# A change to a kernel

A Trainium2 kernel in Tile for eight cores. Each change is traced through the code before it is run; then its result is given, and at the end why.

## The inputs

From the reference program:

~~~python
kernel_name = 'mk_adj_resnorm_d1_adj_r2_7b90ea'
_drawn_inputs = setup_float32
def setup_float32(seed: int=0):
    np.random.seed(seed)
    _w = jnp.asarray
    def _rec_inputs():
        import jax
        import jax.numpy as jnp
        _gk = jax.random.key(0)
        x = -0.000929 + 1 * jax.random.normal(jax.random.fold_in(_gk, 1), (1354, 256), jnp.float32)
        _w = (1.0 + jnp.arange(1354, dtype=jnp.float32)) ** (-0.5)
        _w = _w / _w.mean()
        _pij = jnp.clip(0.0118168 * _w[:, None] * _w[None, :], 0.0, 1.0)
        _a = jax.random.uniform(jax.random.fold_in(_gk, 2), (1354, 1354)) < _pij
        _af = _a.astype(jnp.float32)
        _af = _af * jax.random.uniform(jax.random.fold_in(_gk, 3), (1354, 1354), jnp.float32, 0.05, 5.22011)
        adj = _af
        return (x, adj)
    x, adj = _rec_inputs()
    def _L0_gnn_setup():
        import jax, jax.numpy as jnp
        import numpy as np
        N = 1024
        HID = 256
        H = 8
        key = jax.random.key(0)
        ks = jax.random.split(key, 8)
        x = jax.random.normal(ks[0], (N, HID), dtype=jnp.float32)
        sp = jax.random.normal(ks[1], (N, N), dtype=jnp.float32)
        zero_mask = jax.random.uniform(ks[2], (N, N)) < 0.2
        spatial_encoding = jnp.where(zero_mask, 0.0, sp)
        edge_encoding = jax.random.normal(ks[3], (N, N), dtype=jnp.float32)
        s = 1.0 / np.sqrt(HID)
        Wq = jax.random.normal(ks[4], (HID, HID * H), dtype=jnp.float32) * s
        Wk = jax.random.normal(ks[5], (HID, HID * H), dtype=jnp.float32) * s
        Wv = jax.random.normal(ks[6], (HID, HID * H), dtype=jnp.float32) * s
        Wout = jax.random.normal(ks[7], (HID * H, HID), dtype=jnp.float32) * (1.0 / np.sqrt(HID * H))
        return {'x': x, 'spatial_encoding': spatial_encoding, 'edge_encoding': edge_encoding, 'Wq': Wq, 'Wk': Wk, 'Wv': Wv, 'Wout': Wout}
    _L0_gnn_all = _L0_gnn_setup()
    _L0_gnn_in = {k: v for k, v in _L0_gnn_all.items() if k in ('Wq', 'Wk', 'Wv', 'Wout')}
    del _L0_gnn_all
    return {'x': x, 'adj': adj, 'L0_gnn_Wq': _L0_gnn_in['Wq'], 'L0_gnn_Wk': _L0_gnn_in['Wk'], 'L0_gnn_Wv': _L0_gnn_in['Wv'], 'L0_gnn_Wout': _L0_gnn_in['Wout']}
def setup_float32(seed=0):
    import zlib
    import numpy as np
    out = dict(_drawn_inputs(seed))
    spreads = {}
    factors = {}
    for name, (base, spread) in spreads.items():
        noise = np.random.default_rng([zlib.crc32(name.encode()), seed]).standard_normal(out[name].shape)
        drawn = base * np.exp(spread * noise) if base else spread * noise
        out[name] = jnp.asarray(drawn.astype(out[name].dtype))
    for name, factor in factors.items():
        out[name] = (out[name] * factor).astype(out[name].dtype)
    return out
def setup_inputs():
    return {k: jnp.asarray(v).astype(jnp.bfloat16) for k, v in setup_float32(0).items()}
~~~

## The kernel

This version passes the check below.

~~~python
import concourse.bass as bass
from concourse import mybir
BF = mybir.dt.bfloat16
F32 = mybir.dt.float32
I32 = mybir.dt.int32
ALU = mybir.AluOpType
ACT = mybir.ActivationFunctionType
AX = mybir.AxisListType
ET = mybir.EngineType
N, D, H = 1354, 256, 8
GROUPS = [list(range(8))]
KP = [128] * 10 + [75]
ADJ_MAX, RL_MIN, RL_MAX = 20.0, 1e-30, 1e8
VAL_MAX = 1e5
B = 8
CHUNKS = [
    dict(nq=256, q0=0, piece=0, sub=0, group=0, t0=0),
    dict(nq=256, q0=256, piece=1, sub=0, group=0, t0=2),
    dict(nq=256, q0=512, piece=2, sub=0, group=1, t0=0),
    dict(nq=256, q0=768, piece=2, sub=1, group=2, t0=0),
    dict(nq=256, q0=1024, piece=3, sub=0, group=3, t0=0),
    dict(nq=74, q0=1280, piece=4, sub=0, group=4, t0=0),
]
OUT_GROUPS = [
    dict(nt=4, q0=0, tq=128),
    dict(nt=2, q0=512, tq=128),
    dict(nt=2, q0=768, tq=128),
    dict(nt=2, q0=1024, tq=128),
    dict(nt=1, q0=1280, tq=74),
]
POOL_SUMS = 1
LAST = 4
PIECES = [(1, 32), (1, 32), (2, 32), (1, 32), (1, 11)]
def input_shard_spec():
    return {"L0_gnn_Wout": (("core_a", "core_b", "hbm"), None)}
def kernel(tc, ins, outs):
    nc = tc.nc
    x, adj = ins["x"], ins["adj"]
    w_in = {n[1]: ins["L0_gnn_W" + n[1]] for n in ("Wq", "Wk", "Wv")}
    wout = ins["L0_gnn_Wout"]
    out = outs[0]
    with (
        tc.manual_schedule(engines={ET.PE, ET.DVE, ET.Activation, ET.Pool, ET.SP}),
        tc.sbuf_pool(name="const", bufs=1) as cp,
        tc.sbuf_pool(name="work", bufs=3) as wp,
        tc.sbuf_pool(name="prob", bufs=6) as pp,
        tc.psum_pool(name="ps_s", bufs=3) as pss,
    ):
        every_e = [cp.tile([128, 8, a, 11, w], BF, name=f"every_e{i}") for i, (a, w) in enumerate(PIECES)]
        mine_e = [cp.tile([128, a, 11, w], BF, name=f"mine_e{i}") for i, (a, w) in enumerate(PIECES)]
        send_o = [cp.tile([128, g["nt"], D], BF, name=f"send_o{i}") for i, g in enumerate(OUT_GROUPS[:LAST])]
        send_l = cp.tile([80, D], BF, name="send_l")
        recv_l = [cp.tile([128, D], BF, name=f"recv_l{t}") for t in range(5)]
        send_f = cp.tile([128, 1], F32, name="send_f")
        recv_f = cp.tile([128, 8], F32, name="recv_f")
        send_x = cp.tile([128, 11, D], BF, name="send_x")
        recv_x = cp.tile([128, 8, 11, D], BF, name="recv_x")
        recv_o = [recv_x[0:16 * g["nt"], i, 0:8, :] if i < POOL_SUMS else recv_x[:, i, 0:g["nt"], :]
                  for i, g in enumerate(OUT_GROUPS[:LAST])]
        every_y = [cp.tile([64, 8, D], BF, name=f"every_y{i}") for i in range(LAST)]
        y_sb = [cp.tile([128, D], BF, name=f"y{i}") for i in range(LAST + 1)]
        shared = [t[:] for t in every_e + recv_l + [recv_f, recv_x] + every_y]
        wt = {nm: cp.tile([128, 2, 2048], BF, name="w" + nm) for nm in "kqv"}
        wo = cp.tile([128, 2, D], BF, name="wo")
        def load_w(nm, p):
            nc.sync.dma_start(out=wt[nm][:, :, 512 * p:512 * (p + 1)],
                              in_=w_in[nm][:, 512 * p:512 * (p + 1)].rearrange("(k p) c -> p k c", p=128))
        warm = cp.tile([128, 512], BF, name="warm")
        nc.gpsimd.memset(warm[:], 0.0)
        load_w("k", 0)
        load_w("k", 1)
        pid = nc.partition_id()
        n0 = pid * 169 + pid // 4
        x_r = cp.tile([85, 2, D], BF, name="x_r")
        nc.scalar.dma_start(out=x_r[:], in_=x[bass.ds(n0, 170), :].rearrange("(a p) f -> p a f", a=2))
        nc.scalar.preload_act_table_set("natural_log_exp_and_others")
        adj_a = cp.tile([128, 1408], BF, name="adj_a")
        adj_c = cp.tile([64, 1408], BF, name="adj_c")
        load_w("k", 2)
        load_w("k", 3)
        for p in range(4):
            load_w("v", p)
        for a in range(4):
            nc.sync.dma_start(out=adj_a[32 * a:32 * a + 32, 0:N], in_=adj[bass.ds(pid * 32 + 256 * a, 32), :])
        nc.sync.dma_start(out=wo[:], in_=wout[:, :].rearrange("(k p) c -> p k c", p=128))
        for p in range(4):
            load_w("q", p)
        nc.sync.dma_start(out=adj_c[0:32, 0:N], in_=adj[bass.ds(pid * 32 + 1024, 32), :])
        nc.sync.dma_start(out=adj_c[32:43, 0:N], in_=adj[bass.ds(pid * 9 + 1280, 11), :])
        off = nc.s_assert_within(B - (pid % 4) * 2, 2, 8, skip_runtime_bounds_check_because="8 - 2 (pid % 4)")
        ident = cp.tile([128, 128], BF, name="ident")
        nc.gpsimd.memset(ident[:], 0.0)
        nc.gpsimd.affine_select(out=ident[:], in_=ident[:], compare_op=ALU.not_equal, fill=1.0,
                                base=0, pattern=[[-1, 128]], channel_multiplier=1)
        nc.gpsimd.memset(adj_a[:, N:1408], 0.0)
        nc.gpsimd.memset(adj_c[:, N:1408], 0.0)
        eps = cp.tile([128, 1], F32, name="eps")
        nc.gpsimd.memset(eps[:], 1e-5)
        minus_half = cp.tile([128, 1], F32, name="minus_half")
        nc.gpsimd.memset(minus_half[:], -0.5)
        tr = {nm: cp.tile([128, 2, 1376], BF, name="t" + nm) for nm in "kqv"}
        vp = cp.tile([128, 11, 258], BF, name="vp")
        for nm in "kq":
            nc.gpsimd.memset(tr[nm][:, :, 1360:1376], 0.0)
        nc.gpsimd.memset(vp[:, :, 256:258], 1.0)
        nc.gpsimd.memset(vp[:, 10, 0:256], 0.0)
        pick = cp.tile([128, 16], BF, name="pick")
        nc.gpsimd.memset(pick[:], 0.0)
        for r in range(8):
            nc.gpsimd.affine_select(out=pick[:], in_=pick[:], compare_op=ALU.not_equal, fill=1.0, base=-16 * r,
                                    pattern=[[-1, 16]], channel_multiplier=1)
        sel = cp.tile([128, 5, 128], BF, name="sel")
        nc.gpsimd.memset(sel[:], 0.0)
        for j in range(5):
            nc.gpsimd.tensor_copy(out=sel[:, j, 16 * j:16 * j + 16], in_=pick[:])
        x_own = [cp.tile([64, 1, D], BF, name="x_own0"), cp.tile([32, 3, D], BF, name="x_own1")]
        for j in range(2):
            nc.sync.dma_start(out=x_own[0][32 * j:32 * j + 32, 0, :], in_=x[bass.ds(pid * 32 + 256 * j, 32), :])
        nc.sync.dma_start(out=x_own[1][:], in_=x[512:1280, :].rearrange("(u r) f -> r u f", u=3)[bass.ds(pid * 32, 32)])
        x_last = cp.tile([74, D], BF, name="x_last")
        nc.gpsimd.memset(send_l[64:80], 0.0)
        ones = cp.tile([128, 1], F32, name="ones")
        nc.gpsimd.memset(ones[:], 1.0)
        nc.sync.dma_start(out=x_last[:, 0:D], in_=x[1280:1354, :])
        with tc.collective(replica_groups=GROUPS, shared_outs=shared, sems=15) as cc:
            sems = cc.sems
            SEM_E, SEM_A, SEM_Y, SEM_L, SEM_FLAG, SEM_SLOW = (0, 1, 8, 2, 2), (3, 4, 5, 6), (7, 7, 13, 9), (10, 10, 10, 11, 12), 13, 14
            waiting = {}
            def gather(dst, src, sem, pattern, whole=None, last=True):
                inc = cc.remote_dma_broadcast_einops(dst, src, remote_sem=sems[sem], **{pattern[0]: pattern[1]})
                total, into = waiting.pop(sem, (0, []))
                total, into = total + inc, into + [dst if whole is None else whole]
                if last:
                    cc.wait_inc(sems[sem], total, acquire=into)
                else:
                    waiting[sem] = total, into
            steps = []
            for ci, c in enumerate(CHUNKS):
                per = 2 if c["nq"] == 256 else 4
                for k in range(0, 11, per):
                    steps.append((ci, list(range(k, min(11, k + per)))))
            po, pts = {}, {}
            nscored = [0]
            def scores_to(count):
                while nscored[0] < min(count, len(steps)):
                    scores(*steps[nscored[0]])
                    nscored[0] += 1
            def scores(ci, ks):
                c = CHUNKS[ci]
                nq, n, kp = c["nq"], len(ks), KP[ks[-1]]
                s = pss.tile([128, n, nq], F32, name="ps_st", tag="s")
                for j, k in enumerate(ks):
                    for d in range(2):
                        nc.tensor.matmul(s[0:KP[k], j, :], lhsT=tr["k"][:, d, B + 128 * k:B + 128 * k + KP[k]],
                                         rhs=tr["q"][:, d, B + c["q0"]:B + c["q0"] + nq], start=d == 0, stop=d == 1)
                es = pp.tile([128, 512], BF, name="es")
                pt = pp.tile([128, 512], BF, name="pt")
                ev = every_e[c["piece"]][:, :, c["sub"]]
                full = n if KP[ks[-1]] == 128 else n - 1
                for j0, j1, rows in ((0, full, 128), (full, n, kp)):
                    if j0 == j1:
                        continue
                    cols = slice(j0 * nq, j1 * nq)
                    nc.scalar.activation(out=es[0:rows, cols], in_=s[0:rows, j0:j1].rearrange("p k q -> p (k q)"),
                                         func=ACT.Exp, scale=1.0 / 16)
                    v3 = lambda t: t[0:rows, cols].rearrange("p (k q) -> p k q", q=nq)
                    if nq == 256:
                        v5 = lambda v: v.rearrange("p k (t r w) -> p k r t w", t=2, w=16)
                        e5 = ev[0:rows, :, ks[j0]:ks[j0] + j1 - j0, :].rearrange("p r k (t w) -> p k r t w", t=2)
                        nc.vector.tensor_tensor(out=v5(v3(pt)), in0=v3(es).rearrange("p k (r t w) -> p k r t w", t=2, w=16),
                                                in1=e5, op=ALU.mult)
                        continue
                    e4 = ev[0:rows, :, ks[j0]:ks[j0] + j1 - j0, :].rearrange("p r k w -> p k r w")
                    parts = [(0, nq, e4)] if nq == 256 else [(0, 72, e4[:, :, :, 0:9]), (72, 74, e4[:, :, 7:8, 9:11])]
                    for a, b, e in parts:
                        split = lambda t: v3(t)[:, :, a:b].rearrange("p k (r w) -> p k r w", w=e.shape[-1])
                        nc.vector.tensor_tensor(out=split(pt), in0=split(es), in1=e, op=ALU.mult)
                pts[ci, ks[0]] = pt
            amax = cp.tile([128, 3], F32, name="amax")
            nc.vector.memset(amax[:], 0.0)
            HALF = 704
            asum = cp.tile([128, 1], F32, name="asum")
            def largest(j, a, rows, first=0):
                nc.vector.tensor_reduce(out=amax[0:rows, j:j + 1], in_=a[0:rows, first:N], axis=AX.X, op=ALU.max,
                                        apply_absolute_value=True)
            def find_keys():
                nc.vector.tensor_reduce(out=amax[:, 0:1], in_=adj_a[:, 0:HALF], axis=AX.X, op=ALU.max, apply_absolute_value=True)
                nc.scalar.activation(out=send_x[:].rearrange("p t f -> p (t f)")[:, 0:N - HALF], in_=adj_a[:, HALF:N], func=ACT.Abs,
                                     accum_out=asum[:])
            def mark_empty(j, a, rows):
                largest(j, a, rows)
                nc.vector.tensor_scalar(out=a[0:rows, N:N + 1], in0=amax[0:rows, j:j + 1], scalar1=0.0, scalar2=None,
                                        op0=ALU.is_equal)
            def prepare(adj_t, i, a=0):
                na, w = PIECES[i]
                j = (0, 0, 1, 0, 1)[i] + a
                src = adj_t[:, :, 32 * j:32 * j + w]
                ee = wp.tile([128, 11, 32], BF, name="ee")
                nc.scalar.activation(out=ee[:, :, 0:w], in_=src, func=ACT.Exp, scale=2.0)
                nc.vector.scalar_tensor_tensor(out=mine_e[i][:, a], in0=src, scalar=0.0, in1=ee[:, :, 0:w],
                                               op0=ALU.not_equal, op1=ALU.mult)
                if a == na - 1:
                    gather(every_e[i][:], mine_e[i][:], SEM_E[i], ("repeat", "R p a k w -> S p R a k w"), last=i != 3)
            with (
                tc.psum_pool(name="ps_a", bufs=1) as psa,
                tc.psum_pool(name="ps_p", bufs=3) as psp,
            ):
                wps = psp.tile([128, 512], F32, name="ps_proj")
                def keep_warm(n, cols):
                    for _ in range(n):
                        nc.tensor.matmul(wps[:, 0:cols], lhsT=warm[:, 0:128], rhs=warm[:, 0:cols], start=True, stop=True)
                keep_warm(15, 256)
                xt = cp.tile([128, 2, 170], BF, name="xt")
                ps_x = pss.tile([128, 2, 2, 86], BF, name="ps_x", tag="s")
                for d in range(2):
                    for a in range(2):
                        nc.tensor.transpose(out=ps_x[:, d, a, 0:85], in_=x_r[:, a, 128 * d:128 * (d + 1)],
                                            identity=ident[0:85, 0:85])
                keep_warm(2, 256)
                nc.vector.tensor_copy(out=xt[:].rearrange("p d (a n) -> p d a n", a=2), in_=ps_x[:, :, :, 0:85])
                nbuf = [0]
                def pbuf():
                    nbuf[0] += 1
                    if nbuf[0] % 2:
                        return psp.tile([128, 2, 256], F32, name="ps_proj")
                    return pss.tile([128, 2, 256], F32, name="ps_proj_s", tag="s")
                def evac(eng, dst, src):
                    if eng == "a":
                        nc.scalar.copy(out=dst, in_=src)
                    else:
                        nc.vector.tensor_copy(out=dst, in_=src)
                def project(nm, p, engs):
                    for d in range(2):
                        ps = pbuf()
                        for c in range(2):
                            col = (2 * p + c) * 256 + 128 * d
                            for kk in range(2):
                                nc.tensor.matmul(ps[:, c, 0:170], lhsT=wt[nm][:, kk, col:col + 128],
                                                 rhs=xt[:, kk, :], start=kk == 0, stop=kk == 1)
                        dst = tr[nm][:, d, bass.ds(off, 1360)].rearrange("p (n c) -> p c n", c=8)[:, 2 * p:2 * p + 2, :]
                        evac(engs[d], dst, ps[:, :, 0:170])
                ps_a = psa.tile([128, 11, 128], BF, name="ps_a")
                def flip_a(k):
                    nc.tensor.transpose(out=ps_a[:, k, :], in_=adj_a[:, 128 * k:128 * (k + 1)], identity=ident[:])
                def fold_out(ks):
                    for k in ks:
                        kv = min(128, N - 128 * k)
                        ps = pbuf()
                        for d in range(2):
                            nc.tensor.matmul(ps[0:kv, 0, :], lhsT=tr["v"][:, d, B + 128 * k:B + 128 * k + kv], rhs=wo[:, d, :],
                                             start=d == 0, stop=d == 1)
                        evac("ad"[k % 2], vp[0:kv, k, 0:256], ps[0:kv, 0, :])
                for p in range(4):
                    project("k", p, "ad")
                nc.gpsimd.memset(tr["k"][:, :, B + N:B + N + 1], 0.0)
                for p in range(4):
                    project("v", p, "ad")
                find_keys()
                for k in range(10):
                    flip_a(k)
                fold_out(range(0, 2))
                nc.vector.tensor_scalar(out=adj_a[:, N:N + 1], in0=amax[:, 0:1], scalar1=asum[:], scalar2=0.0, op0=ALU.add,
                                        op1=ALU.is_equal)
                fold_out(range(2, 6))
                flip_a(10)
                fold_out(range(6, 8))
                prepare(ps_a, 0)
                project("q", 0, "ad")
                project("q", 1, "ad")
                adj_t = send_x[:].rearrange("p t f -> p (t f)")[:, 0:1056].rearrange("p (k w) -> p k w", k=11)
                nc.scalar.copy(out=adj_t, in_=ps_a[:, :, 32:128])
                project("q", 2, "ad")
                project("q", 3, "ad")
                fold_out(range(8, 11))
                scores_to(3)
            with (
                tc.psum_pool(name="ps_o", bufs=4, reuse_waits="tile") as pso,
                tc.psum_pool(name="ps_r", bufs=1, reuse_waits="tile") as psr,
            ):
                def values(ci, ks):
                    c = CHUNKS[ci]
                    g = OUT_GROUPS[c["group"]]
                    nq, tq = c["nq"], g["tq"]
                    pt = pts.pop((ci, ks[0]))
                    if ks[0] == 0:
                        po[ci] = [pso.tile([128, 512], F32, name="ps_ot") for t in range(nq // tq)]
                    for j, k in enumerate(ks):
                        for t, o in enumerate(po[ci]):
                            nc.tensor.matmul(o[0:tq, 0:257], lhsT=pt[0:KP[k], j * nq + tq * t:j * nq + tq * (t + 1)],
                                             rhs=vp[0:KP[k], k, 0:257], start=k == 0, stop=k == 10)
                rl = cp.tile([128, 11], F32, name="rl")
                nc.gpsimd.memset(rl[:], 1.0)
                def in_range(dst, src):
                    nc.vector.tensor_scalar(out=dst, in0=src, scalar1=RL_MIN, scalar2=None, op0=ALU.is_ge)
                    nc.vector.scalar_tensor_tensor(out=dst, in0=src, scalar=RL_MAX, in1=dst, op0=ALU.is_le, op1=ALU.mult)
                safe = cp.tile([128, 27], F32, name="safe")
                vmax = cp.tile([128, 13], F32, name="vmax")
                nc.gpsimd.memset(vmax[:], 0.0)
                def largest_value(j, v):
                    nc.vector.tensor_reduce(out=vmax[0:v.shape[0], j:j + 1], in_=v, axis=AX.X, op=ALU.max,
                                            apply_absolute_value=True)
                def inputs_safe():
                    nc.vector.tensor_scalar(out=safe[:, 11:14], in0=amax[:], scalar1=ADJ_MAX, scalar2=None, op0=ALU.is_le)
                    nc.vector.tensor_scalar(out=safe[:, 14:27], in0=vmax[:], scalar1=VAL_MAX, scalar2=None, op0=ALU.is_le)
                def share_unsafe():
                    in_range(safe[:, 0:11], rl[:])
                    least = cp.tile([128, 1], F32, name="least")
                    nc.vector.tensor_reduce(out=least[:], in_=safe[:], axis=AX.X, op=ALU.min)
                    nc.vector.tensor_scalar(out=send_f[:], in0=least[:], scalar1=0.0, scalar2=None, op0=ALU.is_equal)
                    gather(recv_f[:], send_f[:], SEM_FLAG, ("repeat", "R p f -> S p (R f)"))
                def normalise(ci):
                    c = CHUNKS[ci]
                    gi = c["group"]
                    g = OUT_GROUPS[gi]
                    tq = g["tq"]
                    for t, o in enumerate(po.pop(ci)):
                        col = c["q0"] // 128 + t
                        rc = rl[0:tq, col:col + 1]
                        nc.vector.reciprocal(out=rc, in_=o[0:tq, 256:257])
                        dst = send_o[gi][0:tq, c["t0"] + t, :] if gi < LAST else send_l[0:74]
                        if t % 2 or gi == LAST:
                            nc.vector.tensor_scalar(out=dst, in0=o[0:tq, 0:256], scalar1=rc, scalar2=None, op0=ALU.mult)
                        else:
                            nc.scalar.activation(out=dst, in_=o[0:tq, 0:256], func=ACT.Copy, scale=rc)
                    if ci + 1 < len(CHUNKS) and CHUNKS[ci + 1]["group"] == gi:
                        return
                    if gi < POOL_SUMS:
                        for t in range(g["nt"]):
                            gather(recv_o[gi][16 * t:16 * t + 16], send_o[gi][:, t], SEM_A[gi],
                                   ("rearrange", "R (S p) f -> S p R f"), whole=recv_o[gi], last=t == g["nt"] - 1)
                    elif gi < LAST:
                        gather(recv_o[gi], send_o[gi][:], SEM_A[gi], ("rearrange", "R (S p) t f -> S (R p) t f"))
                    else:
                        for t in range(5):
                            gather(recv_l[t][:], send_l[16 * t:16 * t + 16], SEM_L[t],
                                   ("repeat", "R p f -> S (R p) f"), last=t >= 2)
                def layernorm(gi, r, rows, on_act=False, on_pool=False):
                    st = wp.tile([128, 6], F32, name="st")
                    mv = wp.tile([128, 2], F32, name="mv")
                    rs = wp.tile([128, 1], F32, name="rs")
                    def stats():
                        nc.vector.bn_stats(out=st[0:rows], in_=r[0:rows, 0:256])
                        nc.vector.bn_aggr(out=mv[0:rows], in_=st[0:rows])
                    def rstd():
                        if on_act:
                            nc.scalar.activation(out=rs[0:rows], in_=mv[0:rows, 1:2], func=ACT.Abs_reciprocal_sqrt,
                                                 bias=eps[0:rows])
                            return
                        if on_pool:
                            nc.gpsimd.tensor_scalar(out=rs[0:rows], in0=mv[0:rows, 1:2], scalar1=1e-5, scalar2=None, op0=ALU.add)
                            nc.gpsimd.tensor_tensor(out=rs[0:rows], in0=rs[0:rows], in1=minus_half[0:rows], op=ALU.pow)
                            return
                        nc.scalar.activation(out=rs[0:rows], in_=mv[0:rows, 1:2], func=ACT.Ln, bias=eps[0:rows])
                        nc.scalar.activation(out=rs[0:rows], in_=rs[0:rows], func=ACT.Exp, scale=-0.5)
                    def scale():
                        nc.vector.tensor_scalar(out=y_sb[gi][0:rows], in0=r[0:rows, 0:256], scalar1=mv[0:rows, 0:1],
                                                scalar2=rs[0:rows], op0=ALU.subtract, op1=ALU.mult)
                    return [stats, rstd, scale]
                def complete(gi):
                    g = OUT_GROUPS[gi]
                    rows = 16 * g["nt"]
                    r = psr.tile([128, 512], F32, name="ps_rt") if gi >= POOL_SUMS else None
                    own = x_own[0][:, 0, :] if gi == 0 else x_own[1][:, gi - 1, :]
                    last = gi == LAST - 1
                    total = r if last else wp.tile([64, D], F32, name="total")
                    def add_head(h):
                        nc.gpsimd.tensor_tensor(out=total[0:rows], in0=own if h == 0 else total[0:rows],
                                                in1=recv_o[gi][:, h, :], op=ALU.add)
                    def add():
                        if last:
                            nc.tensor.matmul(r[:, 0:D], lhsT=ident[0:32, :], rhs=own, start=True, stop=False)
                        for t in range(g["nt"]):
                            nc.tensor.matmul(r[:, 0:D], lhsT=sel[:, t, :], rhs=recv_o[gi][:, t, :],
                                             start=t == 0 and not last, stop=t == g["nt"] - 1)
                    def residual():
                        if POOL_SUMS <= gi < LAST - 1:
                            nc.vector.tensor_tensor(out=total[0:rows], in0=r[0:rows, 0:D], in1=own, op=ALU.add)
                        stats()
                    def share():
                        gather(every_y[gi][0:rows], y_sb[gi][0:rows], SEM_Y[gi], ("repeat", "R p f -> S p R f"),
                               whole=every_y[gi][:], last=gi in (1, 3))
                        for g in ((), (0, 1), (), (3,))[gi]:
                            store(g)
                    stats, rstd, scale = layernorm(gi, total, rows, on_act=last, on_pool=not last)
                    if gi == 2:
                        return [add, lambda: (residual(), rstd()), scale, share]
                    adds = [add] if gi >= POOL_SUMS else [lambda h=h: add_head(h) for h in range(8)]
                    return adds + [residual, rstd, lambda: (scale(), share())]
                def store(gi):
                    g = OUT_GROUPS[gi]
                    for c in range(g["nt"] // 2):
                        q0 = g["q0"] + 256 * c
                        nc.sync.dma_start(out=out[q0:q0 + 256, :].rearrange("(r p) f -> p r f", p=32),
                                          in_=every_y[gi][32 * c:32 * c + 32, :, :])
                todo = {}
                def flip_c():
                    ps_c = psr.tile([128, 11, 64], BF, name="ps_rt")
                    for k in range(11):
                        nc.tensor.transpose(out=ps_c[:, k, 0:43], in_=adj_c[0:43, 128 * k:128 * (k + 1)],
                                            identity=ident[0:43, 0:43])
                    todo[9] = [lambda: prepare(ps_c, 3)]
                    todo[11] = [lambda: prepare(ps_c, 4)]
                todo[0] = [lambda: prepare(adj_t, 1)]
                todo[1] = [lambda: prepare(adj_t, 2, 0)]
                todo[2] = [lambda: prepare(adj_t, 2, 1)]
                todo[3] = [lambda: largest(2, adj_a, 128, HALF)]
                todo[4] = [lambda: mark_empty(1, adj_c, 43)]
                todo[7] = [flip_c]
                for j, v in enumerate([vp[:, k, 0:D] for k in range(11)] + [x_own[1][:, 2, :], x_last[:]]):
                    todo.setdefault(12 + j, []).append(lambda j=j, v=v: largest_value(j, v))
                todo[25] = [inputs_safe]
                for i, (ci, ks) in enumerate(steps):
                    for f in todo.pop(i, []):
                        f()
                    scores_to(i + 4)
                    values(ci, ks)
                    if ks[-1] == 10:
                        normalise(ci)
                        if ci in (1, 2, 3):
                            stages = complete(ci - 1)
                            if ci == 3:
                                share_2 = stages.pop()
                                todo[i + 5], todo[i + 7] = stages[0:2], stages[2:]
                                continue
                            for j, f in enumerate(stages):
                                todo.setdefault(i + ((2, 2, 3, 4, 5, 6, 6, 7, 9, 10, 10) if ci <= POOL_SUMS else (4, 4, 5, 6))[j], []).append(f)
                nc.scalar.preload_act_table_set("abs_reciprocal_sqrt_and_small")
                share_2()
                share_unsafe()
                store(2)
                r3 = pss.tile([128, 512], F32, name="ps_r3", tag="s")
                nc.tensor.matmul(r3[0:74, 0:D], lhsT=ident[0:74, 0:74], rhs=x_last[:], start=True, stop=False)
                add, stats, rstd, share = complete(LAST - 1)
                idle = pso.tile([128, 512], F32, name="ps_ot")
                for _ in range(6):
                    nc.tensor.matmul(idle[:, 0:256], lhsT=ident[:], rhs=warm[:, 0:256], start=True, stop=True)
                for f in (add, stats, rstd, share):
                    f()
                for _ in range(4):
                    nc.tensor.matmul(idle[:, 0:256], lhsT=ident[:], rhs=warm[:, 0:256], start=True, stop=True)
                for t in range(5):
                    nc.tensor.matmul(r3[0:74, 0:D], lhsT=sel[:, t, 0:74], rhs=recv_l[t][:], start=False, stop=t == 4)
                stats, rstd, scale = layernorm(LAST, r3, 74, on_act=True)
                stats()
                rstd()
                ps_f = pso.tile([128, 512], F32, name="ps_ot")
                nc.tensor.matmul(ps_f[0:1, 0:8], lhsT=ones[:], rhs=recv_f[:], start=True, stop=True)
                scale()
                nc.scalar.dma_start(out=out[1280:1354, :], in_=y_sb[LAST][0:74])
                total = wp.tile([1, 1], F32, name="total")
                nc.vector.tensor_reduce(out=total[:], in_=ps_f[0:1, 0:8], axis=AX.X, op=ALU.add)
                unsafe = wp.tile([1, 1], I32, name="unsafe")
                nc.vector.tensor_scalar(out=unsafe[:], in0=total[:], scalar1=0.0, scalar2=None, op0=ALU.is_gt)
                flag = nc.values_load(unsafe[:], min_val=0, max_val=1)
            with (
                tc.If(flag > 0),
                tc.sbuf_pool(name="slow", bufs=1) as sp,
                tc.psum_pool(name="ps_row", bufs=1) as psl,
                tc.psum_pool(name="ps_tp", bufs=1) as pst,
            ):
                nc.scalar.preload_act_table_set("natural_log_exp_and_others")
                def first_row(t):
                    return nc.s_assert_within(t * 128 - (t // 10) * 54, 0, 1226,
                                              skip_runtime_bounds_check_because="128 t for t < 10, 1226 for t = 10")
                with tc.For_i(0, 11, 1) as t:
                    r0 = first_row(t)
                    a_t = sp.tile([128, N], BF, name="a_t")
                    nc.sync.dma_start(out=a_t[:], in_=adj[bass.ds(r0, 128), :])
                    q_t = sp.tile([128, 2, 128], BF, name="q_t")
                    nc.vector.tensor_copy(out=q_t[:], in_=tr["q"][:, :, B:B + N][:, :, bass.ds(r0, 128)])
                    s = psl.tile([128, 3, 512], F32, name="ps_row_t")
                    for j in range(3):
                        n = min(512, N - 512 * j)
                        for d in range(2):
                            nc.tensor.matmul(s[:, j, 0:n], lhsT=q_t[:, d, :], rhs=tr["k"][:, d, B + 512 * j:B + 512 * j + n],
                                             start=d == 0, stop=d == 1)
                    nz = wt["v"][:, 1, 0:N]
                    nc.vector.tensor_scalar(out=nz, in0=a_t[:], scalar1=0.0, scalar2=None, op0=ALU.not_equal)
                    sc = sp.tile([128, N], F32, name="sc")
                    nc.vector.tensor_scalar(out=sc[:], in0=a_t[:], scalar1=2.0, scalar2=None, op0=ALU.mult)
                    for j in range(3):
                        n = min(512, N - 512 * j)
                        row = sc[:, 512 * j:512 * j + n]
                        nc.vector.scalar_tensor_tensor(out=row, in0=s[:, j, 0:n], scalar=1.0 / 16, in1=row, op0=ALU.mult,
                                                       op1=ALU.add)
                    nc.vector.tensor_tensor(out=sc[:], in0=sc[:], in1=nz, op=ALU.mult)
                    pen = sp.tile([128, N], F32, name="pen")
                    nc.vector.tensor_scalar(out=pen[:], in0=nz, scalar1=1.0, scalar2=1e6, op0=ALU.subtract, op1=ALU.mult)
                    nc.vector.tensor_tensor(out=sc[:], in0=sc[:], in1=pen[:], op=ALU.add)
                    m = sp.tile([128, 1], F32, name="m")
                    nc.vector.tensor_reduce(out=m[:], in_=sc[:], axis=AX.X, op=ALU.max)
                    nc.vector.tensor_scalar(out=m[:], in0=m[:], scalar1=-1.0, scalar2=None, op0=ALU.mult)
                    l = sp.tile([128, 1], F32, name="l")
                    nc.scalar.activation(out=sc[:], in_=sc[:], func=ACT.Exp, bias=m[:], accum_out=l[:])
                    nc.vector.tensor_tensor(out=a_t[:], in0=sc[:], in1=nz, op=ALU.mult)
                    tp = pst.tile([128, 11, 128], BF, name="ps_tp_t")
                    pt = wt["q"][:, 0, 0:1408].rearrange("p (k q) -> p k q", k=11)
                    for k in range(11):
                        kv = min(128, N - 128 * k)
                        nc.tensor.transpose(out=tp[0:kv, k, :], in_=a_t[:, 128 * k:128 * k + kv], identity=ident[:])
                    nc.vector.tensor_copy(out=pt[:, 0:10], in_=tp[:, 0:10])
                    nc.vector.tensor_copy(out=pt[0:74, 10], in_=tp[0:74, 10])
                    o = pss.tile([128, 512], F32, name="ps_ox", tag="s")
                    for k in range(11):
                        kv = min(128, N - 128 * k)
                        nc.tensor.matmul(o[:, 0:D], lhsT=pt[0:kv, k, :], rhs=vp[0:kv, k, 0:D], start=k == 0, stop=k == 10)
                    nc.vector.reciprocal(out=l[:], in_=l[:])
                    nc.vector.tensor_scalar(out=send_x[:, bass.ds(t, 1), :].rearrange("p a f -> p (a f)"), in0=o[:, 0:D],
                                            scalar1=l[:], scalar2=None, op0=ALU.mult)
                gather(recv_x[:], send_x[:], SEM_SLOW, ("repeat", "R p t f -> S p R t f"))
                with tc.For_i(0, 11, 1) as t:
                    r0 = first_row(t)
                    x_t = sp.tile([128, D], BF, name="x_t")
                    nc.sync.dma_start(out=x_t[:], in_=x[bass.ds(r0, 128), :])
                    heads = wt["v"][:, 0, :].rearrange("p (r f) -> p r f", r=8)
                    nc.vector.tensor_copy(out=heads, in_=recv_x[:, :, bass.ds(t, 1), :].rearrange("p r a f -> p r (a f)"))
                    o = pss.tile([128, 512], F32, name="ps_ox", tag="s")
                    nc.tensor.matmul(o[:, 0:D], lhsT=ident[:], rhs=x_t[:], start=True, stop=False)
                    for r in range(8):
                        nc.tensor.matmul(o[:, 0:D], lhsT=ident[:], rhs=heads[:, r, :], start=False, stop=r == 7)
                    for f in layernorm(LAST, o, 128):
                        f()
                    nc.sync.dma_start(out=out[bass.ds(r0, 128), :], in_=y_sb[LAST][:])
~~~

## The check

Each version is built for the chip and then run in the instruction-level simulator with its race detector on. The run must end, and the outputs must be finite and agree with the reference within bounds. A version can fail by a data race, a semaphore race, a deadlock, NaN or inf, wrong values, a read of memory that it has not written, or a refusal by the build. The simulator fills memory that was never written with NaN and refuses most reads of bytes that still belong to an earlier tile. Tile gives a tile its slot at its first write; tiles of one tag take their slots in the order in which the code first writes them, while other ready work may be reordered; a deadlock over slots is found when the kernel is built.

## Change 1, to the kernel above

~~~diff
--- before.py
+++ after.py
@@ -11,7 +11,7 @@
 GROUPS = [list(range(8))]
 KP = [128] * 10 + [75]
 ADJ_MAX, RL_MIN, RL_MAX = 20.0, 1e-30, 1e8
-VAL_MAX = 1e5
+VAR_MAX = 1e12
 B = 8
 CHUNKS = [
     dict(nq=256, q0=0, piece=0, sub=0, group=0, t0=0),
@@ -57,8 +57,9 @@
         recv_x = cp.tile([128, 8, 11, D], BF, name="recv_x")
         recv_o = [recv_x[0:16 * g["nt"], i, 0:8, :] if i < POOL_SUMS else recv_x[:, i, 0:g["nt"], :]
                   for i, g in enumerate(OUT_GROUPS[:LAST])]
-        every_y = [cp.tile([64, 8, D], BF, name=f"every_y{i}") for i in range(LAST)]
-        y_sb = [cp.tile([128, D], BF, name=f"y{i}") for i in range(LAST + 1)]
+        width = [D + 2 * (i == LAST - 1) for i in range(LAST + 1)]
+        every_y = [cp.tile([64, 8, width[i]], BF, name=f"every_y{i}") for i in range(LAST)]
+        y_sb = [cp.tile([128, width[i]], BF, name=f"y{i}") for i in range(LAST + 1)]
         shared = [t[:] for t in every_e + recv_l + [recv_f, recv_x] + every_y]
         wt = {nm: cp.tile([128, 2, 2048], BF, name="w" + nm) for nm in "kqv"}
         wo = cp.tile([128, 2, D], BF, name="wo")
@@ -80,8 +81,7 @@
         load_w("k", 3)
         for p in range(4):
             load_w("v", p)
-        for a in range(4):
-            nc.sync.dma_start(out=adj_a[32 * a:32 * a + 32, 0:N], in_=adj[bass.ds(pid * 32 + 256 * a, 32), :])
+        nc.sync.dma_start(out=adj_a[:, 0:N], in_=adj[0:1024, :].rearrange("(a s r) f -> s a r f", s=8, r=32)[bass.ds(pid, 1)])
         nc.sync.dma_start(out=wo[:], in_=wout[:, :].rearrange("(k p) c -> p k c", p=128))
         for p in range(4):
             load_w("q", p)
@@ -114,11 +114,11 @@
         for j in range(5):
             nc.gpsimd.tensor_copy(out=sel[:, j, 16 * j:16 * j + 16], in_=pick[:])
         x_own = [cp.tile([64, 1, D], BF, name="x_own0"), cp.tile([32, 3, D], BF, name="x_own1")]
-        for j in range(2):
-            nc.sync.dma_start(out=x_own[0][32 * j:32 * j + 32, 0, :], in_=x[bass.ds(pid * 32 + 256 * j, 32), :])
+        nc.sync.dma_start(out=x_own[0][:, 0, :], in_=x[0:512, :].rearrange("(a s r) f -> s a r f", s=8, r=32)[bass.ds(pid, 1)])
         nc.sync.dma_start(out=x_own[1][:], in_=x[512:1280, :].rearrange("(u r) f -> r u f", u=3)[bass.ds(pid * 32, 32)])
         x_last = cp.tile([74, D], BF, name="x_last")
         nc.gpsimd.memset(send_l[64:80], 0.0)
+        nc.gpsimd.memset(y_sb[LAST - 1][:, D:D + 2], 0.0)
         ones = cp.tile([128, 1], F32, name="ones")
         nc.gpsimd.memset(ones[:], 1.0)
         nc.sync.dma_start(out=x_last[:, 0:D], in_=x[1280:1354, :])
@@ -293,15 +293,9 @@
                 def in_range(dst, src):
                     nc.vector.tensor_scalar(out=dst, in0=src, scalar1=RL_MIN, scalar2=None, op0=ALU.is_ge)
                     nc.vector.scalar_tensor_tensor(out=dst, in0=src, scalar=RL_MAX, in1=dst, op0=ALU.is_le, op1=ALU.mult)
-                safe = cp.tile([128, 27], F32, name="safe")
-                vmax = cp.tile([128, 13], F32, name="vmax")
-                nc.gpsimd.memset(vmax[:], 0.0)
-                def largest_value(j, v):
-                    nc.vector.tensor_reduce(out=vmax[0:v.shape[0], j:j + 1], in_=v, axis=AX.X, op=ALU.max,
-                                            apply_absolute_value=True)
+                safe = cp.tile([128, 14], F32, name="safe")
                 def inputs_safe():
                     nc.vector.tensor_scalar(out=safe[:, 11:14], in0=amax[:], scalar1=ADJ_MAX, scalar2=None, op0=ALU.is_le)
-                    nc.vector.tensor_scalar(out=safe[:, 14:27], in0=vmax[:], scalar1=VAL_MAX, scalar2=None, op0=ALU.is_le)
                 def share_unsafe():
                     in_range(safe[:, 0:11], rl[:])
                     least = cp.tile([128, 1], F32, name="least")
@@ -334,13 +328,15 @@
                         for t in range(5):
                             gather(recv_l[t][:], send_l[16 * t:16 * t + 16], SEM_L[t],
                                    ("repeat", "R p f -> S (R p) f"), last=t >= 2)
-                def layernorm(gi, r, rows, on_act=False, on_pool=False):
+                def layernorm(gi, r, rows, on_act=False, on_pool=False, wide=None):
                     st = wp.tile([128, 6], F32, name="st")
                     mv = wp.tile([128, 2], F32, name="mv")
                     rs = wp.tile([128, 1], F32, name="rs")
                     def stats():
                         nc.vector.bn_stats(out=st[0:rows], in_=r[0:rows, 0:256])
                         nc.vector.bn_aggr(out=mv[0:rows], in_=st[0:rows])
+                        if wide is not None:
+                            nc.vector.tensor_scalar(out=wide, in0=mv[0:rows, 1:2], scalar1=VAR_MAX, scalar2=None, op0=ALU.is_gt)
                     def rstd():
                         if on_act:
                             nc.scalar.activation(out=rs[0:rows], in_=mv[0:rows, 1:2], func=ACT.Abs_reciprocal_sqrt,
@@ -353,7 +349,7 @@
                         nc.scalar.activation(out=rs[0:rows], in_=mv[0:rows, 1:2], func=ACT.Ln, bias=eps[0:rows])
                         nc.scalar.activation(out=rs[0:rows], in_=rs[0:rows], func=ACT.Exp, scale=-0.5)
                     def scale():
-                        nc.vector.tensor_scalar(out=y_sb[gi][0:rows], in0=r[0:rows, 0:256], scalar1=mv[0:rows, 0:1],
+                        nc.vector.tensor_scalar(out=y_sb[gi][0:rows, 0:D], in0=r[0:rows, 0:256], scalar1=mv[0:rows, 0:1],
                                                 scalar2=rs[0:rows], op0=ALU.subtract, op1=ALU.mult)
                     return [stats, rstd, scale]
                 def complete(gi):
@@ -381,7 +377,8 @@
                                whole=every_y[gi][:], last=gi in (1, 3))
                         for g in ((), (0, 1), (), (3,))[gi]:
                             store(g)
-                    stats, rstd, scale = layernorm(gi, total, rows, on_act=last, on_pool=not last)
+                    stats, rstd, scale = layernorm(gi, total, rows, on_act=last, on_pool=not last,
+                                                   wide=y_sb[gi][0:rows, D:D + 1] if last else None)
                     if gi == 2:
                         return [add, lambda: (residual(), rstd()), scale, share]
                     adds = [add] if gi >= POOL_SUMS else [lambda h=h: add_head(h) for h in range(8)]
@@ -391,7 +388,7 @@
                     for c in range(g["nt"] // 2):
                         q0 = g["q0"] + 256 * c
                         nc.sync.dma_start(out=out[q0:q0 + 256, :].rearrange("(r p) f -> p r f", p=32),
-                                          in_=every_y[gi][32 * c:32 * c + 32, :, :])
+                                          in_=every_y[gi][32 * c:32 * c + 32, :, 0:D])
                 todo = {}
                 def flip_c():
                     ps_c = psr.tile([128, 11, 64], BF, name="ps_rt")
@@ -406,8 +403,6 @@
                 todo[3] = [lambda: largest(2, adj_a, 128, HALF)]
                 todo[4] = [lambda: mark_empty(1, adj_c, 43)]
                 todo[7] = [flip_c]
-                for j, v in enumerate([vp[:, k, 0:D] for k in range(11)] + [x_own[1][:, 2, :], x_last[:]]):
-                    todo.setdefault(12 + j, []).append(lambda j=j, v=v: largest_value(j, v))
                 todo[25] = [inputs_safe]
                 for i, (ci, ks) in enumerate(steps):
                     for f in todo.pop(i, []):
@@ -440,15 +435,19 @@
                     nc.tensor.matmul(idle[:, 0:256], lhsT=ident[:], rhs=warm[:, 0:256], start=True, stop=True)
                 for t in range(5):
                     nc.tensor.matmul(r3[0:74, 0:D], lhsT=sel[:, t, 0:74], rhs=recv_l[t][:], start=False, stop=t == 4)
-                stats, rstd, scale = layernorm(LAST, r3, 74, on_act=True)
+                wide_l = cp.tile([74, 1], BF, name="wide_l")
+                stats, rstd, scale = layernorm(LAST, r3, 74, on_act=True, wide=wide_l[:])
                 stats()
                 rstd()
                 ps_f = pso.tile([128, 512], F32, name="ps_ot")
                 nc.tensor.matmul(ps_f[0:1, 0:8], lhsT=ones[:], rhs=recv_f[:], start=True, stop=True)
+                ones_b = vp[:, 0, 256:257]
+                nc.tensor.matmul(ps_f[0:1, 8:9], lhsT=ones_b[0:74], rhs=wide_l[:], start=True, stop=True)
+                nc.tensor.matmul(ps_f[0:1, 9:17], lhsT=ones_b[0:32], rhs=every_y[LAST - 1][0:32, :, D], start=True, stop=True)
                 scale()
                 nc.scalar.dma_start(out=out[1280:1354, :], in_=y_sb[LAST][0:74])
                 total = wp.tile([1, 1], F32, name="total")
-                nc.vector.tensor_reduce(out=total[:], in_=ps_f[0:1, 0:8], axis=AX.X, op=ALU.add)
+                nc.vector.tensor_reduce(out=total[:], in_=ps_f[0:1, 0:17], axis=AX.X, op=ALU.add)
                 unsafe = wp.tile([1, 1], I32, name="unsafe")
                 nc.vector.tensor_scalar(out=unsafe[:], in0=total[:], scalar1=0.0, scalar2=None, op0=ALU.is_gt)
                 flag = nc.values_load(unsafe[:], min_val=0, max_val=1)
~~~

### Trace

**Step 1. Hunks in order.**
- `VAL_MAX` becomes `VAR_MAX = 1e12`.
- `width` is [256, 256, 256, 258, 256]; `every_y[3]` becomes [64, 8, 258] and `y_sb[3]` becomes [128, 258].
- Four `adj_a` loads become one, from a [1, 4, 32, 1354] view of `adj`.
- Two `x_own[0]` loads become one, from a [1, 2, 32, 256] view of `x`.
- A Pool memset of `y_sb[3][:, 256:258]` is added.
- `safe` shrinks to 14 columns; `vmax`, `largest_value` and their write in `inputs_safe` go.
- `layernorm` takes `wide` and adds a DVE write in `stats`; `scale` and `store` are cut to `0:D`.
- `complete` passes `wide` for group 3; the `todo` entries 12 to 24 for `largest_value` go.
- The tail gains `wide_l`, `ones_b`, two matmuls into `ps_f`, and a reduction over 17 columns.

**Step 2. Does the merged `adj` load put the right rows in the right partitions?** In `"(a s r) f -> s a r f"` with s=8, r=32, 1024 rows give a=4. Row index is 256a + 32s + r. With `[bass.ds(pid, 1)]`, s = pid, so the walk gives rows 256a + 32 pid + r, a outer and r inner. The destination `adj_a[:, 0:N]` walks partitions 0 to 127, so partition 32a + r gets row 256a + 32 pid + r. For pid=3: a=0, r=0 is row 96; a=1, r=5 is row 357 in partition 37; a=3, r=31 is row 895 in partition 127. The removed loop had `adj[bass.ds(pid * 32 + 256 * a, 32), :]` into `32 * a`, the same map. The last possible row is 768 + 224 + 31 = 1023, inside the tensor.

**Step 3. Is the DMA itself legal?** The source is rank 4 with a leading 1, the destination rank 2; both hold 128 × 1354 elements in the same walk order. The destination keeps its partitions in dim 0, so the Trainium skill's DMA warning about later SBUF dims that step whole partitions does not apply to the printed pattern. The stepping is on the DRAM side, where that page says blocking may be done. The slowest non-1 dims are 4 and 128, which by the page's rule gives k = 4 engines unless the pattern is split: slower, not wrong. Each descriptor run is 2708 bytes and each engine has about 32, far below 65,535. Whether the builder demands equal shapes of the two sides is not settled by any printed line; every printed plain load happens to have equal shapes. This remains a residual risk of a refusal.

**Step 4. The `x_own[0]` load.** 512 rows with s=8, r=32 give a=2, so the view is [1, 2, 32, 256] against `x_own[0][:, 0, :]` = [64, 256]. Partition 32a + r receives row 256a + 32 pid + r, as before. The same open point as step 3 applies and nothing further.

**Step 5. Are all bytes of the wider `y_sb[3]` written before they are sent?** `share` sends `y_sb[gi][0:rows]`, which for gi=3 is [32, 258]. Columns 0 to 255 come from `scale` (`0:D`). Column 256 is written by `wide=y_sb[gi][0:rows, D:D + 1]` in `stats`, called through `residual`. Column 257 holds the zero from `nc.gpsimd.memset(y_sb[LAST - 1][:, D:D + 2], 0.0)`. The memset and the DVE write overlap at column 256; the memset comes earlier in code, and Tile tracks the write-after-write, so 1s or 0s from DVE survive. The gather follows `scale()` in `lambda: (scale(), share())`. No unwritten byte leaves the core.

**Step 6. Receiving side.** The destination `every_y[3][0:32]` is [32, 8, 258] and the pattern `R p f -> S p R f` repeats the [32, 258] source into slot R: the shapes agree. `SEM_Y[3]` is 9, used by no other gather, and `last=gi in (1, 3)` is true, so `wait_inc` is issued with `acquire=[every_y[3][:]]`. `store` takes `0:D` out of [32, 8, 258], giving [32, 8, 256] against the output view's [32, 8, 256]. For groups 0 to 2 the width is 256 and `0:D` is the whole row.

**Step 7. Can the new PE read of `every_y[3]` run before the data arrives, or hang?** `rhs=every_y[LAST - 1][0:32, :, D]` stands after `share` in the code, so it is a read after the acquire; `recv_l` and `recv_o` reach PE through the same helper. PE waits in its queue at that matmul. What it waits for is the sends of all eight cores, which need group-3 matmuls and layernorm that precede it on each engine. `scale()` for the last group is DVE work and does not depend on this matmul. No cycle appears.

**Step 8. Are the three `ps_f` matmuls legal and do they spare each other's data?** Columns are 0:8, 8:9 and 9:17, in one 2 KiB bank. Each has `start=True`. The PSUM page says this clears written-bits over the bank, not data, and nothing accumulates later here. `scores` also places two groups of 256 fp32 in one bank and then reads both. Operands: `ones_b` is `vp[:, 0, 256:257]`, BF, set by `memset(vp[:, :, 256:258], 1.0)` and not overwritten, since `fold_out` writes 0:256. `ones_b[0:74]` is [74, 1] with `wide_l` [74, 1]; `ones_b[0:32]` is [32, 1] with an rhs of [32, 8] at a step of 258. Both pairs are BF and start at partition 0. The first matmul stays fp32 on both sides. All 17 columns read by `tensor_reduce` are written, on partition 0, and the reduction is on DVE after PE through Tile.

**Step 9. `wide_l` and its write.** `stats` writes [74, 1] from `mv[0:74, 1:2]`, one SBUF input, comparison to BF in SBUF. It is produced before the matmul that reads it. No accumulation in BF takes place, and the partial sums are fp32.

**Step 10. Removed blocks.** `safe` columns 0:11 come from `in_range`, 11:14 from `inputs_safe` at step 25; the min reduction covers exactly 14 columns. No `vmax` or `VAL_MAX` is left. Steps number 5 × 6 + 3 = 33. The assignments `todo[i + 5]` and `todo[i + 7]` at ci=3, i=23, hit 28 and 30, where nothing else sits. The removed reductions on `x_last` and `x_own[1]` carried no wait that later readers lack, since PE and DVE readers get their own from Tile.

**Step 11. Flag and values.** With normal inputs the variance is far below 1e12, so the new columns are 0 and the flag stays 0. Otherwise the flag stays common: group 3's marks are gathered to all cores and the last group is computed identically on each. In the slow path `y_sb[LAST]` keeps width 256 and `wide` is `None`. SBUF growth is tens of bytes, offset by `vmax` and the narrower `safe`.

**Step 12. Weighing.** No race, unwritten read or wrong value was found. The riskiest new access is PE's read of column D in `every_y[3]`, closed by `cc.wait_inc(sems[sem], total, acquire=into)` together with the memset and the `wide` write. The one doubt left is the rank mismatch in the two merged loads, which could only be a refusal by the build. The forecast is a pass.

Verdict before the run: it passes the check (chance of passing: 80 in 100).

### Result

The version passed the check.

## Why change 1 passed

A near version read memory that it had not written, or went out of bounds:

~~~text
concourse.bass_interp.WorkerFailure: Worker process crashed during simulation: 2 (exit code 1), 7 (exit code 1), 8 (exit code 1)
Worker 2 raised RuntimeError: Attempt to read data for sbuf tensor y3_139 (id: 37) accessed memory that's partially uninitialized
(The other workers' errors are in this exception's `raised`, and on stderr.)
~~~

From that version to this one:

~~~diff
--- before.py
+++ after.py
@@ -82,6 +82,5 @@
         for p in range(4):
             load_w("v", p)
-        for a in range(4):
-            nc.sync.dma_start(out=adj_a[32 * a:32 * a + 32, 0:N], in_=adj[bass.ds(pid * 32 + 256 * a, 32), :])
+        nc.sync.dma_start(out=adj_a[:, 0:N], in_=adj[0:1024, :].rearrange("(a s r) f -> s a r f", s=8, r=32)[bass.ds(pid, 1)])
         nc.sync.dma_start(out=wo[:], in_=wout[:, :].rearrange("(k p) c -> p k c", p=128))
         for p in range(4):
@@ -116,9 +115,9 @@
             nc.gpsimd.tensor_copy(out=sel[:, j, 16 * j:16 * j + 16], in_=pick[:])
         x_own = [cp.tile([64, 1, D], BF, name="x_own0"), cp.tile([32, 3, D], BF, name="x_own1")]
-        for j in range(2):
-            nc.sync.dma_start(out=x_own[0][32 * j:32 * j + 32, 0, :], in_=x[bass.ds(pid * 32 + 256 * j, 32), :])
+        nc.sync.dma_start(out=x_own[0][:, 0, :], in_=x[0:512, :].rearrange("(a s r) f -> s a r f", s=8, r=32)[bass.ds(pid, 1)])
         nc.sync.dma_start(out=x_own[1][:], in_=x[512:1280, :].rearrange("(u r) f -> r u f", u=3)[bass.ds(pid * 32, 32)])
         x_last = cp.tile([74, D], BF, name="x_last")
         nc.gpsimd.memset(send_l[64:80], 0.0)
+        nc.gpsimd.memset(y_sb[LAST - 1][:, D:D + 2], 0.0)
         ones = cp.tile([128, 1], F32, name="ones")
         nc.gpsimd.memset(ones[:], 1.0)
~~~

The easiest place to break is the widened send of group 3. `share` sends `y_sb[gi][0:rows]`, now [32, 258]: `scale` writes `0:D` (columns 0 to 255), and `stats` writes one more through `wide=y_sb[gi][0:rows, D:D + 1]`, column 256. Nothing in the tail writes column 257. Only `nc.gpsimd.memset(y_sb[LAST - 1][:, D:D + 2], 0.0)` does, and it stands well before the gather.

The near version differs by that line and by the two merged loads. Its message names a read of the sbuf tensor `y3_139` as "partially uninitialized", and `y_sb[3]` is the tile named `y3`. The message names no instruction, but the broadcast in `share` is the only place in the code that reads `y_sb[3]`. The deciding rule, that every byte sent by a repeating broadcast such as this one must have been written, comes from the check and the message.

The bytes PE uses were sound in either version: `every_y[LAST - 1][0:32, :, D]` picks column 256, and `acquire=into` makes this read wait for the count. Column 257 is only padding, but it travels with the rest. The merged loads keep the row map 256a + 32 pid + r, and the build took their [1, 4, 32, N] and [1, 2, 32, D] views.

The trace in hindsight. The forecast was right, by the real cause: step 5 asked whether all bytes of the wider `y_sb[3]` are written, and closed it with the memset over columns 256 and 257, exactly the line the near version lacks. Recounted: 128 rows in the first merged load and 64 in the second, 17 columns in `ps_f`, 14 in `safe`, 33 steps with entries at 28 and 30.



Step 3 left open whether source and destination of different rank are taken; the pass settles this for these two loads. Its k = 4 engines rests on the skill page's rule; not run on a chip.

To carry over. When a change widens a tile that is sent whole by a repeating broadcast such as this one, count its columns against its writers: padding that no reader uses must still be written before the send.
